# A change to a kernel

A Trainium2 kernel in raw Bass. Each change is traced through the code before it is run; then its result is given, and at the end why.

## The inputs

From the reference program:

~~~python
kernel_name = 'mk_macaron_d2_jaxref_r8_0a67de'
~~~

The reference program's inputs, by name, type and shape:

~~~text
L0_attn_hidden_states: float32 [16, 256, 256]
L0_attn_Wq: float32 [256, 1024]
L0_attn_Wk: float32 [256, 1024]
L0_attn_Wv: float32 [256, 2048]
L0_attn_Wg: float32 [256, 2048]
L0_attn_Ws: float32 [256, 1024]
L0_attn_Wo: float32 [2048, 256]
L0_attn_g_norm_weight: float32 [128]
L0_ffn_gate_w: float32 [64, 256]
L0_ffn_w_gate: float32 [64, 256, 128]
L0_ffn_w_up: float32 [64, 256, 128]
L0_ffn_w_down: float32 [64, 128, 256]
L1_attn_Wi: float32 [256, 256]
L1_attn_Wf: float32 [256, 256]
L1_attn_Wg: float32 [256, 256]
L1_attn_Wo: float32 [256, 256]
L1_attn_gnorm_w: float32 [256]
L1_ffn_lut: float32 [16]
L1_ffn_gate_idx: int32 [688, 256]
L1_ffn_up_idx: int32 [688, 256]
L1_ffn_down_idx: int32 [256, 688]
~~~

## The kernel

This version passes the check below. Parts that the changes do not touch are left out, as marked.

~~~python
import itertools
from contextlib import ExitStack
import concourse.bass as bass
from concourse import mybir
F32 = mybir.dt.float32
F32R = mybir.dt.float32r
U32 = mybir.dt.uint32
I32 = mybir.dt.int32
ALU = mybir.AluOpType
ACT = mybir.ActivationFunctionType
AX = mybir.AxisListType
P = 128
D = 256
DC = D // P
B, T = 16, 256
# ... lines 16 to 18 left out
H, DK, DV, M = 16, 64, 128, 64
INTER = 688
NLUT = 16
FT = -(-INTER // P)
FLAST = INTER - (FT - 1) * P
WIDE = DC * H * DV
LCOL = INTER * D // (P * B)
PIECE = 2048
# ... lines 27 to 31 left out
UP_AT = 64
# ... lines 33 to 59 left out
    engine.nop(nofuse=True)
def flat_rows(matrix):
    return matrix.rearrange("a b -> (a b)").rearrange("(p c) -> p c", p=P)
def constants(nc, mem):
    c = {
        "ident": mem.sb("ident", [P, P]),
        "causal": mem.sb("causal", [P, 3, P]),
        "minus_half": mem.sb("minus_half", [P, 8]),
        "earlier": mem.sb("earlier", [P, P]),
# ... lines 69 to 76 left out
    with nc.Block(no_gpsimd_drain=True) as block:
        @block.gpsimd
        def _(pool):
# ... lines 80 to 91 left out
            for k in range(4):
                own = slice(32 * k, 32 * k + 32)
# ... lines 94 to 110 left out
def moe_router(nc, cst, tag, past, x_src, gate_w, rows, fresh, slot_tok, counts, behind=()):
# ... lines 112 to 115 left out
    S = 3
    ZFIRST = 5
    NG = E // 4
    NB = 6
    TRIPLES = (range(0, 3), range(3, 6), range(6, 8), range(8, 11), range(11, 14), range(14, 16))
    with ExitStack() as ctx:
# ... lines 122 to 153 left out
        bank = [mem.ps(f"bank{k}", [P, 512]) for k in range(NB)]
# ... lines 155 to 205 left out
        with nc.Block(no_gpsimd_drain=True) as block:
# ... lines 207 to 324 left out
            def _(dve):
# ... lines 326 to 359 left out
                for j in range(NJ):
# ... lines 361 to 369 left out
                    for u in range(2):
                        dve.wait_ge(maskT[u], j + 1)
                        at = slice((2 * j + u) * P, (2 * j + u + 1) * P)
                        nc.vector.tensor_tensor_scan(cum[:, at], cst["causal"][:, 1, :], psM[u][:, :], 0.0,
                                                     ALU.mult, ALU.add).then_inc(keyed[u], 1)
# ... lines 375 to 380 left out
                for half in range(2):
                    own = slice(half * (NG // 2), (half + 1) * (NG // 2))
                    nc.vector.tensor_tensor(out=reached[:, own, :], in0=cst["slot_row"][:, :].unsqueeze(1).to_broadcast([P, NG // 2, CAP]),
                                            in1=local[:, own, P + 1].unsqueeze(2).to_broadcast([P, NG // 2, CAP]),
                                            op=ALU.is_ge).then_inc(reached_ok, 1)
                    dve.wait_ge(reached_ok, half + 1)
                    for g in range(own.start, own.stop):
                        nc.vector.scalar_tensor_tensor(out=holds[:, g, :], in0=cst["slot_row"][:, :], scalar=passed[:, g:g + 1],
                                                       in1=reached[:, g, :], op0=ALU.is_lt, op1=ALU.mult).then_inc(holds_ok, 1)
                for k in itertools.filterfalse(by_sign, range(4 * len(TRIPLES))):
# ... lines 391 to 395 left out
                    for r in range(n):
                        e = 4 * (first + r) + e4
                        under_slot = nc.vector.scalar_tensor_tensor(out=under[:, rank(k) % 2, r, :], in0=ps[:, r, 0:P], scalar=cst["slot_col"][:, 0:1],
                                                                    in1=cst["causal"][:, 1, :], op0=ALU.is_le, op1=ALU.mult,
# ... lines 400 to 405 left out
                for signed in (by_four[:, 0:split, 1], by_four[:, :, 3]):
                    nc.vector.tensor_scalar(signed, signed, 0.5, float(P // 2), ALU.mult, ALU.add).then_inc(halved, 1)
                nc.vector.tensor_scalar(fill[:, :], tbase[:, :], 0.0, cst["slot_pad"][:, 0:1], ALU.is_equal, ALU.mult).then_inc(filled, 1)
# ... lines 409 to 416 left out
            def _(pe):
                def turn(j):
                    for u in range(2):
# ... lines 420 to 422 left out
                        for h in range(2):
                            for c in range(DC):
                                nc.tensor.transpose(psT[u][:, c, h * P:(h + 1) * P], row[:, j, u, h, c * P:(c + 1) * P],
                                                    cst["ident"][:, :]).then_inc(turned[u], 1)
                def score(j):
                    for u in range(2):
# ... lines 429 to 431 left out
                        for h in range(2):
                            for c in range(DC):
                                mm = nc.tensor.matmul(psL[u][:, h, :], lnT[:, u, c, h * P:(h + 1) * P], gwT[:, c, :],
                                                      start=(c == 0), stop=(c == DC - 1))
                            mm.then_inc(logits[u], 1)
                def occupy(n):
                    for k in range(n):
                        nc.tensor.transpose(psF[:, :], cst["ident"][:, :], cst["ident"][:, :])
                pe.wait_ge(gw_here, 16)
                for c in range(DC):
                    nc.tensor.transpose(psG[:, c, :], gw_in[:, c * P:(c + 1) * P], cst["ident"][0:E, 0:E]).then_inc(gw_turned, 1)
# ... lines 443 to 448 left out
                for j in range(NJ):
                    for u in range(2):
# ... lines 451 to 453 left out
                        nc.tensor.transpose(psM[u][:, :], chosen[:, u, :, :].rearrange("p h e -> p (h e)"),
                                            cst["ident"][:, :]).then_inc(maskT[u], 1)
# ... lines 456 to 463 left out
                nc.tensor.matmul(psG[:, 0, 0:NG], cst["earlier"][:, :], local[:, :, P - 1], start=True, stop=True).then_inc(lo_ps, 1)
                for u in range(2):
                    pe.wait_ge(keyed[u], NJ)
                for k in range(4 * len(TRIPLES)):
# ... lines 468 to 472 left out
                    own = slice(32 * e4, 32 * e4 + 32)
                    for r in range(n):
                        mm = nc.tensor.matmul(ps[:, r, :], holds[own, first + r, :], local[own, first + r, 0:P + 1], start=True, stop=True)
                    mm.then_inc(picked[by_sign(k)], 1)
# ... lines 477 to 480 left out
def moe_experts(nc, cst, tag, past, rows, w_gate, w_up, w_down, slot_tok, stream_a, stream_b, pool_dma, run, wide=None, scales_here=None, turns=None):
    U = 8
    V = 8
    W = 4
    AHEAD = 6
    with ExitStack() as ctx:
# ... lines 487 to 523 left out
        def half_of(h):
            piece = pieces[h // 2]
            at = slice((h % 2) * (PIECE // 2), (h % 2 + 1) * (PIECE // 2))
            return piece["raw"][:, at], piece["high"][:, at], piece["low"][:, at], piece["scale"]
        wgv = w_gate.rearrange("e (c p) f -> e p c f", p=P)
        wuv = w_up.rearrange("e (c p) f -> e p c f", p=P)
        with nc.Block(no_gpsimd_drain=True) as block:
# ... lines 531 to 565 left out
            def _(pe):
                def rows_turned(e):
# ... lines 568 to 571 left out
                    for c in range(DC):
                        nc.tensor.transpose(psX[u][:, c, :], xg[:, e % U, c * P:(c + 1) * P], cst["ident"][:, :]).then_inc(turned[u], 1)
                def hidden(e):
# ... lines 575 to 579 left out
                    for g, w in enumerate((wg, wu)):
                        for c in range(DC):
                            mm = nc.tensor.matmul(psH[u][:, g, :], w[:, e % V, c, :], xgT[:, u, c, :],
                                                  start=(c == 0), stop=(c == DC - 1))
                        mm.then_inc(hid[u], 1)
# ... lines 585 to 590 left out
                def turn_group(k):
# ... lines 592 to 595 left out
                    at = 0
                    for src in srcs:
                        rows, cols = src.shape
                        mm = nc.tensor.transpose(psW[k % 2][0:cols, at:at + rows], src, cst["ident"][0:rows, 0:rows])
                        at += rows
                    mm.then_inc(raw_turned, 1)
# ... lines 602 to 647 left out
            def _(dve):
                def low_part(h):
# ... lines 650 to 653 left out
                    else:
                        dve.wait_ge(scales_here, 16 * 2)
                        nc.vector.scalar_tensor_tensor(out=low, in0=raw, scalar=scale, in1=high, op0=ALU.mult,
                                                       op1=ALU.subtract).then_inc(piece_low, 1)
                def weighted(e):
# ... lines 659 to 662 left out
                    nc.vector.tensor_scalar(y[:, e % W, :], psY[u][:, :], xg[:, k, D + e:D + e + 1], 0.5, ALU.mult, ALU.mult).then_inc(y_ok[u], 1)
# ... lines 664 to 671 left out
                for e in range(E):
# ... lines 673 to 676 left out
                    nc.vector.tensor_tensor(out=hT[:, u, :], in0=psH[u][:, 1, :], in1=sil[:, u, :],
                                            op=ALU.mult).then_inc(gated[u], 1)
# ... lines 679 to 696 left out
def attention(nc, cst, w, tag, past, stream_a, stream_b, x_out, second, zero_row, indices, looked_up):
    HQ = 4
    QPB = H // HQ
    TT = T // P
    NH = HQ // 2
    N = QPB * B
    with ExitStack() as ctx:
# ... lines 704 to 711 left out
        lnT = mem.sb("lnT", [P, 2, DC, T], F32R)
        qT = mem.sb("qT", [P, NH, T])
        kT = mem.sb("kT", [P, NH, T])
        em = mem.sb("em", [P, TT, HQ * M])
        emT = mem.sb("emT", [P, NH, T])
        v = mem.sb("v", [P, 2, TT, HQ * DV])
# ... lines 718 to 724 stand in the diff
        mxs = mem.sb("mxs", [P, TT * HQ])
        sm = mem.sb("sm", [P, TT * HQ])
        es = mem.sb("es", [P, TT * HQ])
        pzT = mem.sb("pzT", [P, NH, T])
        ss = mem.sb("ss", [P, TT * HQ])
        ms = mem.sb("ms", [P, TT * HQ])
        orstd = mem.sb("orstd", [P, TT, HQ])
        o1 = mem.sb("o1", [P, TT, HQ * DV])
        o2 = o1
        oT = mem.sb("oT", [P, 2, HQ, T], F32R)
        index = mem.sb("index", [P, 3, LCOL], I32)
        pick = mem.sb("pick", [P, 3, LCOL])
        found = mem.sb("found", [P, 3, LCOL])
        psA = [mem.ps(f"psA{k}", [P, 512]) for k in range(2)]
        psB = [mem.ps(f"psB{k}", [P, 512]) for k in range(2)]
        psC = [mem.ps(f"psC{k}", [P, 512]) for k in range(2)]
# ... lines 741 to 755 stand in the diff
        bv = stream_b[0:NTOK, :].rearrange("(b t p) d -> b p t d", t=TT, p=P)
        ov = x_out[0:NTOK, :].rearrange("(b t p) d -> b p t d", t=TT, p=P)
        def over_slots(stat):
# ... lines 759 to 764 stand in the diff
                def load(b):
                    if b > 0:
                        sp.wait_ge(xacc_ok, b)
                        sp.wait_ge(ln_ps, b)
                    sp.dma_start(xab[:, 0, :, :], av[b]).then_inc(x_here, 16)
                    sp.dma_start(xab[:, 1, :, :], bv[b]).then_inc(x_here, 16)
# ... lines 771 to 782 left out
                for b in range(B):
                    if b + 1 < B:
                        load(b + 1)
                    for t in range(TT):
                        at = (TT * b + t) * P
                        sp.dma_start(second[at:at + P, :], zero_row).then_inc(zeroed, 16)
# ... lines 789 to 798 left out
            def _(pool):
# ... lines 800 to 802 left out
                def rstd_of_stream(b):
# ... lines 804 to 806 left out
                    nc.gpsimd.tensor_tensor(out=rstd[:, :], in0=ve[:, :], in1=cst["minus_half"][:, 0:TT], op=ALU.pow).then_inc(rstd_ok, 1)
# ... lines 808 to 812 left out
                def look_up(b, codes):
                    for c in codes:
                        if c == 0:
# ... lines 816 to 819 left out
                            nc.gpsimd.tensor_scalar(found[:, :, :], index[:, :, :], 0.0, w["lut"][:, 0:1],
                                                    ALU.is_equal, ALU.mult).then_inc(looked, 1)
                        else:
                            pool.wait_ge(looked, NLUT * b + c)
                            nc.gpsimd.tensor_scalar(pick[:, :, :], index[:, :, :], float(c), w["lut"][:, c:c + 1],
                                                    ALU.is_equal, ALU.mult).then_inc(picked, 1)
# ... lines 826 to 832 left out
                for n in range(N):
# ... lines 834 to 842 left out
                    nc.gpsimd.tensor_tensor(out=flat(orstd[:, :, :]), in0=ms[:, :], in1=cst["minus_half"][:, 0:TT * HQ], op=ALU.pow).then_inc(orstd_ok, 1)
                    pool.wait_ge(orstd_ok, n + 1)
                    pool.wait_ge(o1_ok, TT * n + TT)
                    for a in range(NH):
                        part = o1[:, :, :].rearrange("p t (h v) -> p t h v", v=DV)[:, :, 2 * a:2 * a + 2, :]
                        nc.gpsimd.tensor_tensor(out=part, in0=part, in1=orstd[:, :, 2 * a:2 * a + 2].unsqueeze(3).to_broadcast([P, TT, 2, DV]),
                                                op=ALU.mult).then_inc(o2_ok, 1)
            @block.scalar
            def _(act):
                def copy(out, in_, done, scale=1.0):
                    nc.scalar.activation(out, in_, ACT.Copy, scale=scale).then_inc(done, 1)
                def high_of_stream(b):
# ... lines 855 to 857 left out
                    copy(lnT[:, 0, :, :].rearrange("p c t -> p (c t)"), psC[0], lnTh_ok)
                def value(m, t):
                    act.wait_ge(v_ps, TT * m + t + 1)
                    copy(v[:, m % 2, t, :], psA[m % 2], v_ok)
                def query(m):
                    act.wait_ge(q_ps, m + 1)
                    copy(flat(qT[:, :, :]), psA[1 - m % 2], q_ok, scale=DK ** -0.5)
                def key(m):
                    act.wait_ge(k_ps, m + 1)
                    copy(flat(kT[:, :, :]), psA[m % 2], k_ok)
                def exp_s(m):
                    act.wait_ge(sc_ok, m + 1)
                    nc.scalar.activation(em[:, :, :], em[:, :, :], ACT.Exp).then_inc(em_ok, 1)
# ... lines 871 to 878 stand in the diff
                    act.wait_ge(g_ps, TT * m + t + 1)
                    nc.scalar.activation(tg[:, t, :], psA[(1 - m % 2) if t == 0 else m % 2], ACT.Tanh, scale=0.5).then_inc(th_ok, 1)
                def high_of_output(n):
                    for a in range(NH):
                        act.wait_ge(ot_ps, NH * n + a + 1)
                        copy(oT[:, 0, 2 * a:2 * a + 2, :].rearrange("p a t -> p (a t)"), psD[:, a, :], oth_ok)
# ... lines 885 to 888 left out
                query(0)
                key(0)
                turned_exps(0)
                gate_tanh(0, 0)
                gate_tanh(0, 1)
                for n in range(N):
# ... lines 895 to 900 stand in the diff
                    nc.scalar.activation(ez, ez, ACT.Exp).then_inc(pe_ok, 1)
                    if ahead:
                        query(n + 1)
                    if n > 0:
                        high_of_output(n - 1)
                    if ahead:
                        key(n + 1)
# ... lines 908 to 919 stand in the diff
                high_of_output(N - 1)
            @block.vector
            def _(dve):
                def moments_of_stream(b):
                    dve.wait_ge(xs_ok, b + 1)
                    for t in range(TT):
# ... lines 926 to 929 left out
                def normalise_stream(b):
                    dve.wait_ge(rstd_ok, b + 1)
                    for t in range(TT):
                        nc.vector.tensor_scalar(ln[:, t, :], xs[:, t, :], mv[:, t, 0:1], rstd[:, t:t + 1],
                                                ALU.subtract, ALU.mult).then_inc(ln_ok, 1)
# ... lines 935 to 938 left out
                def low_of_output(n):
                    for a in range(NH):
                        dve.wait_ge(oth_ok, NH * n + a + 1)
                        nc.vector.tensor_tensor(out=oT[:, 1, 2 * a:2 * a + 2, :].rearrange("p a t -> p (a t)"), in0=psD[:, a, :],
                                                in1=oT[:, 0, 2 * a:2 * a + 2, :].rearrange("p a t -> p (a t)"),
                                                op=ALU.subtract).then_inc(otl_ok, 1)
                def add_output(n):
                    dve.wait_ge(out_ps, n + 1)
                    dve.wait_ge(xacc_ok, n // QPB + 1)
                    if n > 0:
                        dve.wait_ge(acc_ok, n)
                    nc.vector.tensor_tensor(out=xacc[:, :, :].rearrange("p t d -> p (t d)"), in0=psC[0],
                                            in1=xacc[:, :, :].rearrange("p t d -> p (t d)"), op=ALU.add).then_inc(acc_ok, 1)
# ... lines 952 to 968 stand in the diff
                    nc.vector.tensor_tensor_scan(rz[:, a, :], cst["causal"][:, 1, 0:1].to_broadcast([P, T]), part, 0.0, ALU.mult, ALU.add).then_inc(scan_ok, 1)
                def invert(m, a):
                    dve.wait_ge(scan_ok, NH * m + a + 1)
                    nc.vector.reciprocal(rz[:, a, :], rz[:, a, :]).then_inc(rz_ok, 1)
                def squares(n):
                    dve.wait_ge(sq_ok, TT * n + TT)
                    nc.vector.reduce_sum(ss[:, :], sq.rearrange("p (s v) -> p s v", v=DV), axis=AX.X).then_inc(ss_ok, 1)
                    dve.wait_ge(ss_ok, n + 1)
                    dve.wait_ge(es_ok, n + 1)
                    nc.vector.scalar_tensor_tensor(out=ms[:, :], in0=ss[:, :], scalar=4.0 / DV, in1=es[:, :],
                                                   op0=ALU.mult, op1=ALU.add).then_inc(ms_ok, 1)
                moments_of_stream(0)
                normalise_stream(0)
                low_of_stream(0)
                clip(0)
                for a in range(NH):
                    running_sum(0, a)
                for a in range(NH):
# ... lines 987 to 993 stand in the diff
                    dve.wait_ge(ok_ps, n + 1)
                    dve.wait_ge(rz_ok, NH * n + NH)
                    nc.vector.tensor_tensor(out=flat(okn), in0=psC[0], in1=flat(rz[:, :, :]), op=ALU.mult).then_inc(okn_ok, 1)
                    if ahead:
                        clip(n + 1)
                    dve.wait_ge(okb_ps, n + 1)
                    nc.vector.reduce_max(mxs[:, :], psC[1].rearrange("p (s m) -> p s m", m=M), axis=AX.X).then_inc(mx_ok, 1)
                    dve.wait_ge(mx_ok, n + 1)
                    nc.vector.tensor_tensor(out=ez, in0=psC[1].rearrange("p (s m) -> p s m", m=M), in1=over_slots(mxs),
                                            op=ALU.subtract).then_inc(sub_ok, 1)
                    dve.wait_ge(pe_ok, n + 1)
                    nc.vector.reduce_sum(sm[:, :], ez, axis=AX.X).then_inc(sm_ok, 1)
                    dve.wait_ge(sm_ok, n + 1)
                    nc.vector.scalar_tensor_tensor(out=es[:, :], in0=sm[:, :], scalar=4.0 * EPS, in1=sm[:, :],
                                                   op0=ALU.mult, op1=ALU.mult).then_inc(es_ok, 1)
                    if q == 2 and b + 1 < B:
                        normalise_stream(b + 1)
                    if q == 1 and b + 1 < B:
                        moments_of_stream(b + 1)
                    dve.wait_ge(ezt_ps, n + 1)
# ... lines 1014 to 1020 stand in the diff
                        running_sum(n + 1, 1)
                        invert(n + 1, 0)
# ... lines 1023 to 1032 stand in the diff
                        gate(n + 1, 1)
# ... lines 1034 to 1040 stand in the diff
            @block.tensor
            def _(pe):
                ident = cst["ident"][:, :]
                def turn_stream(b):
                    pe.wait_ge(ln_ok, TT * b + TT)
                    if b > 0:
                        pe.wait_ge(pzt_ok, QPB * b - 1)
                    for t in range(TT):
                        for c in range(DC):
                            mm = nc.tensor.transpose(psC[0][:, c * T + t * P:c * T + (t + 1) * P], ln[:, t, c * P:(c + 1) * P], ident)
                    mm.then_inc(ln_ps, 1)
                def project(name, dst, m, t, width, ready):
                    at_col = m % QPB * width
                    for c in range(DC):
                        mm = split_matmul(nc, dst, [lnT[:, part, c, t * P:(t + 1) * P] for part in range(2)],
                                          [w[name][part][:, c, at_col:at_col + width] for part in range(2)],
                                          c == 0, c == DC - 1)
                    if ready is not None:
                        mm.then_inc(ready, 1)
                def project_turned(name, dst, m, ready):
                    for a in range(NH):
                        col = (m % QPB * NH + a) * 2 * DK
                        for c in range(DC):
                            mm = split_matmul(nc, dst[:, a * T:(a + 1) * T], [w[name][part][:, c, col:col + 2 * DK] for part in range(2)],
                                              [lnT[:, part, c, :] for part in range(2)], c == 0, c == DC - 1)
                    mm.then_inc(ready, 1)
                def value(m, t):
# ... lines 1068 to 1071 left out
                    else:
                        pe.wait_ge(v_ok, TT * m + 1)
                    project("v", psA[m % 2], m, t, HQ * DV, v_ps)
                def slots(m):
                    if m > 0:
                        pe.wait_ge(tg_ok, TT * m)
                    bank = psA[1 - m % 2]
                    project("s", bank[:, 0:HQ * M], m, 0, HQ * M, None)
                    project("s", bank[:, HQ * M:2 * HQ * M], m, 1, HQ * M, s_ps)
# ... lines 1081 to 1083 left out
                def key(m):
                    pe.wait_ge(v_ok, TT * m + 2)
                    project_turned("k", psA[m % 2], m, k_ps)
                def gate(m, t):
                    if t == 0:
                        pe.wait_ge(q_ok, m + 1)
                    else:
                        pe.wait_ge(k_ok, m + 1)
                    project("g", psA[(1 - m % 2) if t == 0 else m % 2], m, t, HQ * DV, g_ps)
                def turn_exps(m):
                    pe.wait_ge(em_ok, m + 1)
                    for t in range(TT):
# ... lines 1096 to 1125 stand in the diff
                    for a in range(NH):
                        pe.wait_ge(at_ok, HQ * n + 2 * a + 2)
                        for i, (t, j) in enumerate(((0, 0), (1, 0), (1, 1))):
                            for h in (2 * a, 2 * a + 1):
                                r = (h % 2) * M
                                mm = nc.tensor.matmul(psC[0][r:r + M, a * T + t * P:a * T + (t + 1) * P], em[:, j, h * M:(h + 1) * M],
                                                      at[:, h, i * P:(i + 1) * P], start=(j == 0), stop=(j == t))
                    mm.then_inc(ok_ps, 1)
                def turn_back(n):
                    pe.wait_ge(okn_ok, n + 1)
                    pe.wait_ge(et_ok, n + 1)
                    for t in range(TT):
                        for a in range(NH):
                            mm = nc.tensor.transpose(psC[1][:, t * HQ * M + a * P:t * HQ * M + (a + 1) * P], okn[:, a, t * P:(t + 1) * P], ident)
                    mm.then_inc(okb_ps, 1)
                def turn_weights(n):
                    pe.wait_ge(pe_ok, n + 1)
                    for t in range(TT):
                        for a in range(NH):
                            mm = nc.tensor.transpose(psC[0][:, a * T + t * P:a * T + (t + 1) * P],
# ... lines 1146 to 1160 stand in the diff
                        for h in (2 * a, 2 * a + 1):
                            for t in range(TT):
                                mm = nc.tensor.transpose(psD[:, a, (h % 2) * T + t * P:(h % 2) * T + (t + 1) * P],
                                                         o2[:, t, h * DV:(h + 1) * DV], ident)
                        mm.then_inc(ot_ps, 1)
                def output(n):
                    pe.wait_ge(otl_ok, NH * n + NH)
                    for t in range(TT):
                        for h in range(HQ):
                            mm = split_matmul(nc, psC[0][:, t * D:(t + 1) * D], [oT[:, part, h, t * P:(t + 1) * P] for part in range(2)],
                                              [w["o"][part][:, n % QPB * HQ + h, :] for part in range(2)], h == 0, h == HQ - 1)
                    mm.then_inc(out_ps, 1)
# ... lines 1173 to 1178 left out
                turn_exps(0)
                gate(0, 0)
                gate(0, 1)
                scores_a(0)
                for n in range(N):
                    ahead = n + 1 < N
# ... lines 1185 to 1190 stand in the diff
                    if ahead:
                        value(n + 1, 1)
                        query(n + 1)
                    turn_weights(n)
                    if ahead:
                        turn_exps(n + 1)
                    if n > 0:
                        turn_output(n - 1)
# ... lines 1199 to 1204 stand in the diff
                            turn_stream((n + 1) // QPB + 1)
                        gate(n + 1, 1)
                    over_j(n)
                    if n > 0:
                        pe.wait_ge(lnTl_ok, min((n + 1) // QPB + (2 if (n + 1) % QPB == QPB - 1 else 1), B))
                        output(n - 1)
                    if ahead:
# ... lines 1212 to 1217 left out
def gate_up_groups(w_gu, wguT):
    groups = []
    for c in range(DC):
        cols = slice(c * P, (c + 1) * P)
        whole = [w_gu[k][:, f, cols] for k in range(2) for f in range(FT - 1)]
        tails = [w_gu[0][0:FLAST, FT - 1, cols], w_gu[1][0:UP_AT - FLAST, FT - 1, cols], w_gu[1][0:FLAST, FT - 1, cols]]
        for first in range(0, len(whole), 4):
            srcs = whole[first:first + 4]
            at, end = first * P, (first + len(srcs)) * P
            if end == TAIL:
                srcs, end = srcs + tails, GUW
            groups.append((wguT[:, 0, c, at:end], wguT[:, 1, c, at:end], srcs, 0))
# ... lines 1230 to 1250 left out
def split_matmul(nc, out, lhs, rhs, first, last):
    nc.tensor.matmul(out, lhs[0], rhs[0], start=first, stop=False)
    nc.tensor.matmul(out, lhs[0], rhs[1], start=False, stop=False)
    return nc.tensor.matmul(out, lhs[1], rhs[0], start=False, stop=last)
def closing(nc, cst, tag, past, sources, x_out, wguT, wdT, whT, woT, norm_w):
# ... lines 1256 to 1258 left out
    SEQ = W // T
    with ExitStack() as ctx:
# ... lines 1261 to 1275 left out
        tf, ti, tg, gate, rest, ai, ag, o, osq, pT = (
            mem.sb(n, [P, DC, W]) for n in "tf ti tg gate rest ai ag o osq pT".split())
# ... lines 1278 to 1300 left out
        def rows_of(f):
            return slice(0, P) if f < FT - 1 else slice(UP_AT, UP_AT + FLAST)
        def high_rows(f):
            return slice(0, P if f < FT - 1 else FLAST)
# ... lines 1305 to 1308 left out
        def flat(a):
            return a.rearrange("p c t -> p (c t)")
        with nc.Block() as block:
            @block.sync
            def _(sp):
                def load_first():
                    for k in range(2):
                        half = slice(2 * k, 2 * k + 2)
# ... lines 1317 to 1341 left out
            def _(pool):
# ... lines 1343 to 1345 left out
                def norm(stage, m):
# ... lines 1347 to 1351 left out
                    nc.gpsimd.tensor_tensor(out=rstd[:, stage, :], in0=ve[:, stage, :], in1=cst["minus_half"][:, 0:G],
                                            op=ALU.pow).then_inc(rstd_ok[stage], 1)
                def gates(m):
                    pool.wait_ge(tf_ok, DC * m + DC)
                    pool.wait_ge(o_ok, DC * SEQ * m)
                    nc.gpsimd.tensor_scalar(gate[:, :, :], tf[:, :, :], 0.5, 0.5, ALU.mult, ALU.add).then_inc(gate_ok, 1)
                    nc.gpsimd.tensor_scalar(rest[:, :, :], tf[:, :, :], -0.25, 0.25, ALU.mult, ALU.add).then_inc(rest_ok, 1)
                def values(m):
                    pool.wait_ge(rest_ok, m + 1)
                    pool.wait_ge(ai_ok, DC * m + DC)
                    nc.gpsimd.tensor_tensor(out=rest[:, :, :], in0=ai[:, :, :], in1=rest[:, :, :], op=ALU.mult).then_inc(val_ok, 1)
# ... lines 1363 to 1365 left out
                def norm_of_scan(m):
# ... lines 1367 to 1369 left out
                    nc.gpsimd.tensor_tensor(out=orstd[:, :], in0=ms[:, :], in1=cst["minus_half"][:, 0:G], op=ALU.pow).then_inc(orstd_ok, 1)
# ... lines 1371 to 1373 left out
                nc.gpsimd.tensor_scalar(nwh[:, :], nw[:, :], 0.5, None, ALU.mult).then_inc(nw_ok, 1)
# ... lines 1375 to 1389 left out
            def _(act):
# ... lines 1391 to 1394 left out
                def silu(stage, m, f):
                    act.wait_ge(gate_ps[stage], FT * m + f + 1)
                    bank = pair[ffn_pair(stage, f)][0]
                    nc.scalar.activation(sil[rows_of(f), stage // 2, f % 2, :], bank[0:rows_of(f).stop - rows_of(f).start, :],
# ... lines 1399 to 1403 left out
                def tanhs(m):
# ... lines 1405 to 1407 left out
                    for k, dst, ready, done in ((0, tf, f_ps, tf_ok), (1, ti, i_ps, ti_ok), (0, tg, g_ps, tg_ok)):
                        for c in range(DC):
                            act.wait_ge(ready, DC * m + c + 1)
                            nc.scalar.activation(dst[:, c, :], pair[k][c], ACT.Tanh, scale=0.5).then_inc(done, 1)
                def squares(m):
                    for c in range(DC):
# ... lines 1414 to 1416 left out
                        nc.scalar.activation(osq[:, c, :], o[:, c, :], ACT.Square).then_inc(osq_ok, 1)
                nc.scalar.activation(hT[32:UP_AT, 0, FT - 1, :].rearrange("p (g t) -> p g t", t=P),
                                     cst["ident"][32:UP_AT, :].unsqueeze(1).to_broadcast([UP_AT - 32, G, P]), ACT.Copy,
# ... lines 1420 to 1452 left out
            def _(dve):
                def add_first():
                    for k in range(2):
                        half = slice(2 * k, 2 * k + 2)
# ... lines 1457 to 1471 left out
                def normalise(stage, m):
# ... lines 1473 to 1475 left out
                    for g in range(G):
                        nc.vector.tensor_scalar(ln[:, stage, g, :], x_of[stage][:, m % 2, g, :], mv[:, stage, g, 0:1],
                                                rstd[:, stage, g:g + 1], ALU.subtract, ALU.mult).then_inc(ln_ok[stage], 1)
# ... lines 1479 to 1483 left out
                def gated(stage, m, f):
# ... lines 1485 to 1490 left out
                    bank = pair[ffn_pair(stage, f)][1 if f < FT - 1 else 0]
                    nc.vector.tensor_tensor(out=hs[to, stage // 2, f % 2, :], in0=bank[n, :], in1=sil[n, stage // 2, f % 2, :],
                                            op=ALU.mult).then_inc(h_ok[stage], 1)
# ... lines 1494 to 1499 left out
                def result(stage, m, k):
# ... lines 1501 to 1510 left out
                    nc.vector.scalar_tensor_tensor(out=out.rearrange("p g d -> p (g d)"), in0=psY[k], scalar=0.5,
                                                   in1=x_of[stage][:, m % 2, 2 * k:2 * k + 2, :].rearrange("p g d -> p (g d)"),
                                                   op0=ALU.mult, op1=ALU.add).then_inc(res_ok[stage], 1)
                def gate_inputs(m):
                    for k, t, a, ready, free, done in ((1, ti, ai, ti_ok, val_ok, ai_ok), (0, tg, ag, tg_ok, pT_ok, ag_ok)):
                        if m > 0:
                            dve.wait_ge(free, m if k == 1 else DC * m)
                        for c in range(DC):
                            dve.wait_ge(ready, DC * m + c + 1)
                            nc.vector.scalar_tensor_tensor(out=a[:, c, :], in0=t[:, c, :], scalar=1.0, in1=pair[k][c],
                                                           op0=ALU.add, op1=ALU.mult).then_inc(done, 1)
                def scans(m):
# ... lines 1523 to 1527 left out
                    for c in range(DC):
                        for b in range(SEQ):
                            at = slice(b * T, (b + 1) * T)
                            nc.vector.tensor_tensor_scan(o[:, c, at], gate[:, c, at], rest[:, c, at], 0.0, ALU.mult, ALU.add).then_inc(o_ok, 1)
                def weighted(m):
# ... lines 1533 to 1536 left out
                    for c in range(DC):
                        nc.vector.scalar_tensor_tensor(out=pT[:, c, :], in0=ag[:, c, :], scalar=nwh[:, c:c + 1], in1=o[:, c, :],
                                                       op0=ALU.mult, op1=ALU.mult).then_inc(pT_ok, 1)
                def mean_square(m):
                    dve.wait_ge(ss_ps, m + 1)
                    nc.vector.tensor_scalar(ms[:, :], psT[0][:, 0:G], 1.0 / D, EPS, ALU.mult, ALU.add).then_inc(ms_ok, 1)
                def mixed(m, k):
# ... lines 1544 to 1546 left out
                    for g in (2 * k, 2 * k + 1):
                        dve.wait_ge(out_ps, 2 * m + g // 2 + 1)
                        nc.vector.scalar_tensor_tensor(out=x3[:, m % 2, g, :], in0=psY[g // 2][:, (g % 2) * D:(g % 2 + 1) * D],
                                                       scalar=orstd[:, g:g + 1], in1=x2[:, m % 2, g, :],
                                                       op0=ALU.mult, op1=ALU.add).then_inc(res_ok[MID], 1)
# ... lines 1552 to 1556 left out
                for i in range(U + 3):
                    first, mid, last, done = unit(i, 0), unit(i, 1), unit(i, 2), unit(i, 3)
# ... lines 1559 to 1606 left out
            def _(pe):
# ... lines 1608 to 1614 left out
                def turn(stage, m, sums):
# ... lines 1616 to 1618 left out
                    for c in range(DC):
                        for g in range(G):
                            mm = nc.tensor.transpose(psT[c][:, g * P:(g + 1) * P], ln[:, stage, g, c * P:(c + 1) * P], cst["ident"][:, :])
                    mm.then_inc(ln_ps[stage], 1)
                def product(dst, weights, stage, ready):
                    for c in range(DC):
                        mm = split_matmul(nc, dst, [weights(part, c) for part in range(2)],
                                          [lnT[:, stage, part, c, :] for part in range(2)], c == 0, c == DC - 1)
                    mm.then_inc(ready, 1)
                def gate_up(stage, m, f):
                    banks = pair[ffn_pair(stage, f)]
# ... lines 1630 to 1636 left out
                def down(stage, m, k):
                    pe.wait_ge(h_lo[stage], FT * m + FT - 1)
                    for g in (2 * k, 2 * k + 1):
# ... lines 1640 to 1646 left out
                        for part in range(2):
                            mm = nc.tensor.matmul(dst, hT[0:UP_AT + FLAST, 0, FT - 1, g * P:(g + 1) * P],
# ... lines 1649 to 1653 left out
                def sums(m):
                    pe.wait_ge(osum_ok, m + 1)
                    psT_free(m)
                    for g in range(G):
                        mm = nc.tensor.matmul(psT[0][:, g:g + 1], osq[:, 0, g * P:(g + 1) * P], cst["causal"][:, 1, 0:1],
                                              start=True, stop=True)
                    mm.then_inc(ss_ps, 1)
                def mix(m):
                    pe.wait_ge(pT_ok, DC * m + DC)
                    for k in range(2):
                        for g in (2 * k, 2 * k + 1):
                            for c in range(DC):
                                mm = nc.tensor.matmul(psY[k][:, (g % 2) * D:(g % 2 + 1) * D], pT[:, c, g * P:(g + 1) * P], woT[:, c, :],
# ... lines 1667 to 1725 left out
def macaron(nc, x, Wq, Wk, Wv, Wg, Ws, Wo, g_norm, gate_w, w_gate, w_up, w_down,
            Wi1, Wf1, Wg1, Wo1, gnorm1, lut, gate_idx, up_idx, down_idx, out):
    rows = nc.dram_tensor("rows", [NTOK + P, ROW], F32, kind="Internal").ap()
# ... lines 1729 to 1735 left out
    with ExitStack() as ctx:
# ... lines 1737 to 1739 left out
        cst = constants(nc, mem)
        with ExitStack() as inner:
# ... lines 1742 to 1749 left out
            for name, src in (("q", Wq), ("k", Wk), ("s", Ws), ("v", Wv), ("g", Wg), ("o", Wo)):
# ... lines 1751 to 1753 left out
                for r in range(cut):
                    at = slice(r * PIECE, (r + 1) * PIECE)
# ... lines 1756 to 1816 left out
~~~

## The check

Each version is built for the chip and then run in the instruction-level simulator with its race detector on. The run must end, and the outputs must be finite and agree with the reference within bounds. A version can fail by a data race, a semaphore race, a deadlock, NaN or inf, wrong values, a read of memory that it has not written, or a refusal by the build. The simulator fills memory that was never written with NaN and refuses most reads of bytes that still belong to an earlier tile.

## Change 1, to the kernel above

~~~diff
--- before.py
+++ after.py
@@ -718,7 +718,8 @@
         tg = mem.sb("tg", [P, TT, HQ * DV])
         rz = mem.sb("rz", [P, NH, T])
         at = mem.sb("at", [P, HQ, 3 * P])
-        bt = at
+        bt = at.rearrange("p h i -> p (h i)")[:, 0:HQ * T].rearrange("p (q s i) -> p q s i", q=2, i=P)
+        state = at.rearrange("p h i -> p (h i)")[:, HQ * T:HQ * T + NH * DV].rearrange("p (a v) -> p a v", a=NH)
         sq = mem.sb("sq", [P, TT * HQ * DV])
         okn = sq[:, 0:NH * T].rearrange("p (a t) -> p a t", a=NH)
         ez = sq[:, NH * T:2 * NH * T].rearrange("p (s m) -> p s m", m=M)
@@ -741,15 +742,15 @@
         psD = mem.ps("psD", [P, 2, 512])
         psO = [psD[:, k, :] for k in range(2)]
         first_banks = psB + [psC[1], psO[0]]
-        second_banks = psB + psO
+        psS = psB[0][:, 0:NH * DV]
         names = ("x_here x_out_done xs_ok xacc_ok stats moments shifted rstd_ok ln_ok ln_ps lnTh_ok lnTl_ok "
                  "v_ps v_ok q_ps q_ok k_ps k_ok g_ps th_ok tg_ok s_ps sc_ok em_ok scan_ok rz_ok et_ps et_ok "
-                 "at_ps at_ok ok_ps okn_ok okb_ps mx_ok sub_ok pe_ok sm_ok es_ok ezt_ps pzt_ok bt_ps bt_ok "
+                 "at_ps at_ok ok_ps st_ps st_ok okn_ok okb_ps mx_ok sub_ok pe_ok sm_ok es_ok ezt_ps pzt_ok bt_ps bt_ok "
                  "ov_ps sq_ok ss_ok ms_ok orstd_ok o1_ok o2_ok ot_ps oth_ok otl_ok out_ps acc_ok "
                  "index_here picked looked looked_out zeroed")
         (x_here, x_out_done, xs_ok, xacc_ok, stats, moments, shifted, rstd_ok, ln_ok, ln_ps, lnTh_ok, lnTl_ok,
          v_ps, v_ok, q_ps, q_ok, k_ps, k_ok, g_ps, th_ok, tg_ok, s_ps, sc_ok, em_ok, scan_ok, rz_ok, et_ps, et_ok,
-         at_ps, at_ok, ok_ps, okn_ok, okb_ps, mx_ok, sub_ok, pe_ok, sm_ok, es_ok, ezt_ps, pzt_ok, bt_ps, bt_ok,
+         at_ps, at_ok, ok_ps, st_ps, st_ok, okn_ok, okb_ps, mx_ok, sub_ok, pe_ok, sm_ok, es_ok, ezt_ps, pzt_ok, bt_ps, bt_ok,
          ov_ps, sq_ok, ss_ok, ms_ok, orstd_ok, o1_ok, o2_ok, ot_ps, oth_ok, otl_ok, out_ps, acc_ok,
          index_here, picked, looked, looked_out, zeroed) = (mem.sem(n) for n in names.split())
         av = stream_a[0:NTOK, :].rearrange("(b t p) d -> b p t d", t=TT, p=P)
@@ -759,6 +760,10 @@
             return stat[:, :].unsqueeze(2).to_broadcast([P, TT * HQ, M])
         def flat(a):
             return a.rearrange("p a b -> p (a b)")
+        def of_parity(p, heads):
+            return heads.rearrange("p (s q v) -> p s q v", q=2, v=DV)[:, :, p, :]
+        def read_out(p):
+            return psD[:, p, :].rearrange("p (s v) -> p s v", v=DV)
         with nc.Block(no_gpsimd_drain=True) as block:
             @block.sync
             def _(sp):
@@ -871,8 +876,11 @@
                 def turned_exps(m):
                     act.wait_ge(scan_ok, NH * m + NH)
                     if m > 0:
-                        act.wait_ge(bt_ps, HQ * m)
+                        act.wait_ge(bt_ps, 2 * m)
                     copy(flat(emT[:, :, :]), psC[1], et_ok)
+                def state_copy(n):
+                    act.wait_ge(st_ps, n + 1)
+                    copy(flat(state), psS, st_ok)
                 def gate_tanh(m, t):
                     if m > 0:
                         act.wait_ge(o1_ok, TT * m)
@@ -895,6 +903,8 @@
                     ahead = n + 1 < N
                     if ahead:
                         value(n + 1, 0)
+                    state_copy(n)
+                    if ahead:
                         exp_s(n + 1)
                         value(n + 1, 1)
                     act.wait_ge(sub_ok, n + 1)
@@ -908,12 +918,12 @@
                         turned_exps(n + 1)
                         if (n + 1) % QPB == QPB - 1 and n + 2 < N:
                             high_of_stream((n + 1) // QPB + 1)
-                    for t in range(TT):
-                        if t == 0:
-                            act.wait_ge(ov_ps, n + 1)
+                    for p in range(2):
+                        if p == 0:
+                            act.wait_ge(ov_ps, 2 * n + 1)
                         else:
-                            act.wait_ge(o1_ok, TT * n + 1)
-                        nc.scalar.activation(sq[:, t * HQ * DV:(t + 1) * HQ * DV], psD[:, t, :], ACT.Square).then_inc(sq_ok, 1)
+                            act.wait_ge(o1_ok, 2 * n + 1)
+                        nc.scalar.activation(of_parity(p, sq), read_out(p), ACT.Square).then_inc(sq_ok, 1)
                     if ahead:
                         gate_tanh(n + 1, 0)
                         gate_tanh(n + 1, 1)
@@ -952,17 +962,23 @@
                 def clip(m):
                     dve.wait_ge(s_ps, m + 1)
                     nc.vector.tensor_scalar(flat(em[:, :, :]), psA[1 - m % 2], -32.0, 32.0, ALU.max, ALU.min).then_inc(sc_ok, 1)
-                def masked(n, ps_ready, done, banks):
+                def masked_first(m):
                     for h in range(HQ):
-                        dve.wait_ge(ps_ready, HQ * n + h + 1)
-                        nc.vector.tensor_tensor(out=at[:, h, :], in0=banks[h][:, 0:3 * P],
-                                                in1=cst["causal"][:, :, :].rearrange("p a i -> p (a i)"), op=ALU.mult).then_inc(done, 1)
+                        dve.wait_ge(at_ps, HQ * m + h + 1)
+                        nc.vector.tensor_tensor(out=at[:, h, :], in0=first_banks[h][:, 0:3 * P],
+                                                in1=cst["causal"][:, :, :].rearrange("p a i -> p (a i)"), op=ALU.mult).then_inc(at_ok, 1)
+                def masked_second(n):
+                    for p in range(2):
+                        dve.wait_ge(bt_ps, 2 * n + p + 1)
+                        nc.vector.tensor_tensor(out=bt[:, p, :, :], in0=psB[p].rearrange("p (s i) -> p s i", i=P),
+                                                in1=cst["causal"][:, 0, :].unsqueeze(1).to_broadcast([P, HQ, P]), op=ALU.mult).then_inc(bt_ok, 1)
                 def gate(m, t):
                     dve.wait_ge(th_ok, TT * m + t + 1)
                     nc.vector.scalar_tensor_tensor(out=tg[:, t, :], in0=tg[:, t, :], scalar=1.0, in1=psA[(1 - m % 2) if t == 0 else m % 2],
                                                    op0=ALU.add, op1=ALU.mult).then_inc(tg_ok, 1)
-                def gated_output(n, t):
-                    nc.vector.tensor_tensor(out=o1[:, t, :], in0=psD[:, t, :], in1=tg[:, t, :], op=ALU.mult).then_inc(o1_ok, 1)
+                def gated_output(n, p):
+                    nc.vector.tensor_tensor(out=of_parity(p, flat(o1[:, :, :])), in0=read_out(p), in1=of_parity(p, flat(tg[:, :, :])),
+                                            op=ALU.mult).then_inc(o1_ok, 1)
                 def running_sum(m, a):
                     dve.wait_ge(et_ps, m + 1)
                     part = psC[1][:, a * T:(a + 1) * T]
@@ -987,7 +1003,7 @@
                     invert(0, a)
                 gate(0, 0)
                 gate(0, 1)
-                masked(0, at_ps, at_ok, first_banks)
+                masked_first(0)
                 for n in range(N):
                     b, q = divmod(n, QPB)
                     ahead = n + 1 < N
@@ -1014,7 +1030,7 @@
                     nc.vector.tensor_tensor(out=flat(pzT[:, :, :]), in0=psC[0], in1=flat(rz[:, :, :]), op=ALU.mult).then_inc(pzt_ok, 1)
                     if n > 0:
                         low_of_output(n - 1)
-                    masked(n, bt_ps, bt_ok, second_banks)
+                    masked_second(n)
                     if ahead:
                         dve.wait_ge(pzt_ok, n + 1)
                         running_sum(n + 1, 0)
@@ -1023,10 +1039,10 @@
                         if (n + 1) % QPB == QPB - 1 and n + 2 < N:
                             low_of_stream((n + 1) // QPB + 1)
                         invert(n + 1, 1)
-                    dve.wait_ge(ov_ps, n + 1)
+                    dve.wait_ge(ov_ps, 2 * n + 2)
                     dve.wait_ge(tg_ok, TT * n + TT)
                     gated_output(n, 1)
-                    dve.wait_ge(sq_ok, TT * n + 1)
+                    dve.wait_ge(sq_ok, 2 * n + 1)
                     gated_output(n, 0)
                     if ahead:
                         gate(n + 1, 0)
@@ -1034,7 +1050,7 @@
                     if n > 0:
                         add_output(n - 1)
                     if ahead:
-                        masked(n + 1, at_ps, at_ok, first_banks)
+                        masked_first(n + 1)
                     squares(n)
                 low_of_output(N - 1)
                 add_output(N - 1)
@@ -1096,30 +1112,47 @@
                         for a in range(NH):
                             mm = nc.tensor.transpose(psC[1][:, a * T + t * P:a * T + (t + 1) * P], em[:, t, a * P:(a + 1) * P], ident)
                     mm.then_inc(et_ps, 1)
-                def causal_scores(lhs, rhs, h, bank, ready):
-                    a, r = h // 2, (h % 2) * DK
-                    nc.tensor.matmul(bank[:, 0:2 * P], lhs[r:r + DK, a, 0:P], rhs[r:r + DK, a, 0:T], start=True, stop=True)
-                    nc.tensor.matmul(bank[:, 2 * P:3 * P], lhs[r:r + DK, a, P:T], rhs[r:r + DK, a, P:T],
-                                     start=True, stop=True).then_inc(ready, 1)
                 def scores_a(m):
                     pe.wait_ge(k_ok, m + 1)
                     pe.wait_ge(q_ok, m + 1)
                     pe.wait_ge(et_ok, m + 1)
                     if m > 0:
-                        pe.wait_ge(bt_ok, HQ * (m - 1) + 2)
+                        pe.wait_ge(bt_ok, 2 * m)
                     for h in range(HQ):
                         if h == 3 and m > 0:
                             pe.wait_ge(o1_ok, TT * m)
                             pe.wait_ge(sq_ok, TT * m)
-                        causal_scores(kT, qT, h, first_banks[h], at_ps)
+                        bank, a, r = first_banks[h], h // 2, (h % 2) * DK
+                        nc.tensor.matmul(bank[:, 0:2 * P], kT[r:r + DK, a, 0:P], qT[r:r + DK, a, 0:T], start=True, stop=True)
+                        nc.tensor.matmul(bank[:, 2 * P:3 * P], kT[r:r + DK, a, P:T], qT[r:r + DK, a, P:T],
+                                         start=True, stop=True).then_inc(at_ps, 1)
+                def state_of_slots(n):
+                    for a in range(NH):
+                        for p in range(2):
+                            h, r = 2 * a + p, p * M
+                            mm = nc.tensor.matmul(psS[r:r + M, a * DV:(a + 1) * DV], em[:, 0, h * M:(h + 1) * M],
+                                                  v[:, n % 2, 0, h * DV:(h + 1) * DV], start=True, stop=True)
+                    mm.then_inc(st_ps, 1)
                 def scores_b(n):
                     pe.wait_ge(pzt_ok, n + 1)
                     pe.wait_ge(et_ok, n + 1)
-                    pe.wait_ge(at_ok, HQ * n + 2)
-                    for h in range(HQ):
-                        if h == 2 and n > 0:
-                            pe.wait_ge(otl_ok, NH * n)
-                        causal_scores(emT, pzT, h, second_banks[h], bt_ps)
+                    pe.wait_ge(st_ok, n + 1)
+                    for a in range(NH):
+                        for t in range(TT):
+                            for p in range(2):
+                                r, own = p * M, slice(t * P, (t + 1) * P)
+                                mm = nc.tensor.matmul(psB[p][:, (a * TT + t) * P:(a * TT + t + 1) * P], emT[r:r + M, a, own], pzT[r:r + M, a, own],
+                                                      start=True, stop=True)
+                                if a == NH - 1 and t == TT - 1:
+                                    mm.then_inc(bt_ps, 1)
+                def state_read(n):
+                    if n > 0:
+                        pe.wait_ge(otl_ok, NH * n)
+                    for a in range(NH):
+                        for p in range(2):
+                            r = p * M
+                            nc.tensor.matmul(psD[:, p, (NH + a) * DV:(NH + a + 1) * DV], pzT[r:r + M, a, P:T], state[r:r + M, a, :],
+                                             start=(a == 0), stop=False, skip_group_check=True)
                 def slots_read(n):
                     if n > 1:
                         pe.wait_ge(acc_ok, n - 1)
@@ -1146,15 +1179,14 @@
                                                      ez[:, t * HQ + 2 * a:t * HQ + 2 * a + 2, :].rearrange("p h m -> p (h m)"), ident)
                     mm.then_inc(ezt_ps, 1)
                 def over_j(n):
-                    if n > 0:
-                        pe.wait_ge(otl_ok, NH * n)
-                    pe.wait_ge(v_ok, TT * n + TT)
-                    pe.wait_ge(bt_ok, HQ * n + HQ)
-                    for h in range(HQ):
-                        for i, (t, j) in enumerate(((0, 0), (1, 0), (1, 1))):
-                            mm = nc.tensor.matmul(psD[:, t, h * DV:(h + 1) * DV], bt[:, h, i * P:(i + 1) * P],
-                                                  v[:, n % 2, j, h * DV:(h + 1) * DV], start=(j == 0), stop=(j == t))
-                    mm.then_inc(ov_ps, 1)
+                    for p in range(2):
+                        pe.wait_ge(bt_ok, 2 * n + p + 1)
+                        for a in range(NH):
+                            for t in range(TT):
+                                h = 2 * a + p
+                                mm = nc.tensor.matmul(psD[:, p, (t * NH + a) * DV:(t * NH + a + 1) * DV], bt[:, p, a * TT + t, :],
+                                                      v[:, n % 2, t, h * DV:(h + 1) * DV], start=False, stop=True, skip_group_check=True)
+                        mm.then_inc(ov_ps, 1)
                 def turn_output(n):
                     for a in range(NH):
                         pe.wait_ge(o2_ok, NH * n + a + 1)
@@ -1185,6 +1217,7 @@
                     if ahead:
                         value(n + 1, 0)
                     slots_read(n)
+                    state_of_slots(n)
                     if ahead:
                         slots(n + 1)
                     turn_back(n)
@@ -1199,6 +1232,7 @@
                     if ahead:
                         key(n + 1)
                     scores_b(n)
+                    state_read(n)
                     if ahead:
                         gate(n + 1, 0)
                         if (n + 1) % QPB == QPB - 1 and n + 2 < N:
~~~

### Trace

1. The hunks, in order.
 - Buffers: `bt` becomes columns 0..1023 of `at` (view [P,2,4,128]). `state` becomes columns 1024..1279 (view [P,2,128]).
 - PSUM and semaphores: `second_banks` goes, `psS` is columns 0..255 of `psB[0]`, and `st_ps` and `st_ok` are added.
 - Helpers: `of_parity` and `read_out`.
 - ACT: `turned_exps` waits for `bt_ps` 2m; `state_copy` is new; the squares go by parity.
 - DVE: `masked_first`, `masked_second`, `gated_output` by parity, and a new `ov_ps` count, with the `sq_ok` count rewritten at the same value.
 - PE: `scores_a` is inlined with `bt_ok` 2m; `state_of_slots`, `scores_b`, `state_read` and `over_j` are new or rewritten, as are the call sites.

2. Space and views. `at` has HQ*3P = 1536 floats per partition, and 1024 + 256 = 1280 fit. For `bt`, 1024 = 2*4*128, so s runs 0..3. In both name lists `st_ps st_ok` stand after `ok_ps`, so the unpacking agrees.

3. Is the arithmetic equal to the old one? The old blocks were (t,j) = (0,0), (1,0), (1,1). The diagonal blocks remain: `emT[r:r+M, a, own]` against `pzT[r:r+M, a, own]` gives [j,i] at column (a*TT+t)*P of `psB[p]`.
 - `masked_second` multiplies by `causal[:, 0, :]`, the mask the old code put on block (0,0). The same triangle fits (1,1).
 - Block (1,0) becomes pz(t=1) times the sum over j in block 0 of em*v. `state_of_slots` forms `em[:, 0, h*M..]`.T @ `v[:, n%2, 0, h*DV..]` at rows p*M, columns a*DV. `state_read` uses `pzT[r:r+M, a, P:T]`, K=64, M=128. This is the same product, reassociated, provided the middle mask is ones; `causal[:, 1, :]` serves elsewhere as the ones multiplier of running sums.

4. Output layout. `over_j` writes `psD[:, p]` at chunk t*NH+a, and `state_read` at NH+a, which is t=1. `of_parity(p, ...)` selects chunk 2s+p with s = t*NH+a, which is 4t+2a+p = t*HQ+h. That matches `o1`, `tg` and `sq`, and the per-(t,h) sum in `squares`.

5. Does accumulation in `psD` survive the written bits? The Trainium skill's PSUM page states that `first_mm` clears bits over the whole bank on the written quadrants, and that a matmul without it overwrites where the bit is clear.
 - For each p, `start=(a == 0)` clears bank p on all 128 partitions and writes columns 256..383.
 - a=1 finds clear bits at 384..511 and overwrites.
 - `over_j` t=0 finds 0..255 clear and overwrites; t=1 finds bits set and adds.
 - Between the two, PE does `gate(n+1, ·)` into psA and perhaps `turn_stream` into psC[0]. Neither is psD, so the bits stay.

6. Row tiles. With K=64 at r=0 and r=64, can two row tiles meet in one bank? In `scores_b` row tile p writes only `psB[p]`; in `state_read` it writes only `psD[:, p]`. `state_of_slots` has K=128 and differs only in output partitions. No meeting is found among the new matmuls; head 3 of `scores_a` (r=64) also writes `psD` bank 0, but `slots_read`'s `at_ok` wait and the waits before head 3 order it against `state_read`.

7. psB[0] as `psS`. Its last content is head 0 of `scores_a(n)`, read by `masked_first(n)`. `slots_read(n)` waits for `at_ok` HQ*n+2a+2, so 4n+4 by a=1, and precedes `state_of_slots` on PE. ACT then copies after `st_ps` n+1. `scores_b` rewrites the bank only after `st_ok` n+1. The removed `at_ok` wait is covered for psB[1] by the same `slots_read` wait.

8. `state` overlaps `at` heads 2 and 3. Could ACT overwrite them while `slots_read` still reads? The TensorE page states matmuls complete in program order, so `st_ps` from the later matmul comes after those reads. `masked_second(n)` writes columns 0..1023 after DVE waited for `ok_ps` n+1. `masked_first(n+1)` overwrites `state` and `bt`, but DVE has already waited for `ov_ps` 2n+2, past `state_read` and both parities. This closes.

9. `em` and `v` as new operands. `state_of_slots(n)` has no wait of its own.
 - `clip(n+1)` overwrites `em` after `s_ps`, which `slots(n+1)` raises; that stands after `state_of_slots(n)` on PE.
 - `v(n)`: `key(m)` on PE waits for `v_ok` TT*m+2 before `k_ps`, and `scores_a(n)` waits for `k_ok` n+1, so both halves are written. That also covers the wait dropped from `over_j`.
 - ACT rewrites slot (n-1)%2 at n+1: the preceding `gate_tanh(n, 0)` waited for `o1_ok` 2n, reached only after DVE's wait `ov_ps` 2n, so `over_j(n-1)` is finished.

10. Counts.
 - n=0: `bt_ps` 1, 2; `bt_ok` 1, 2; `ov_ps` 1, 2; `sq_ok` 1, 2; `o1_ok` 1, 2.
 - n=7: `masked_second` waits for 15, 16; ACT waits for `ov_ps` 15, then `o1_ok` 15.
 - n=63 (last): 127, 128. `turned_exps(n+1)` waits for 2n+2 and `scores_a(n+1)` waits for `bt_ok` 2n+2, both reachable. Each of these semaphores has one incrementing engine, with increments in issue order.

11. The readers of psD. ACT squares bank 0 at `ov_ps` 2n+1 while PE may write bank 1, a different bank. DVE reads bank 1 after 2n+2. ACT reads bank 1 after `o1_ok` 2n+1, when DVE has finished there. DVE reads bank 0 after `sq_ok` 2n+1, when ACT has finished there. No same-bank pair overlaps. `state_read` waits for `otl_ok` NH*n, so the old transposed outputs have been read by ACT and DVE. At n=0 bank 0 held head 3's scores, covered by `at_ok` 4.

12. `sq` by parity now has p=0 writing chunks 4 and 6, which lie in `ez`. Does someone still read `ez`? `turn_weights(n)` precedes `over_j` on PE. DVE's `sm` reduction was waited for by `sm_ok` n+1 before `masked_second`, whose `bt_ok` gates `over_j`. ACT's `ov_ps` 2n+1 is later than both.

13. Deadlock. ACT now waits for `st_ps` n+1 before `exp_s(n+1)`. PE reaches it through `value(n+1, 0)`, `slots_read(n)` and `state_of_slots(n)`. These need `masked_first(n)` and older work, not `exp_s(n+1)`. `scores_b(n)` needs `st_ok` n+1, which ACT gives early. At n=63 `state_copy` stands outside `if ahead`, so it still runs. DVE's `running_sum(n+1)` follows `masked_second(n)`, before ACT's `turned_exps(n+1)`: the chain is forward.

14. Legality. `masked_second`, `gated_output` and the squares take at most one PSUM tensor input. Matmul outputs stay in one bank and operands share start rows 0 or 64. The tail lines of PE's block are left out; nothing printed conflicts with them.

15. Weighing. No fault was found. The riskiest new access is the `start=False` accumulation in `over_j` over `state_read`; `start=(a == 0)` per bank, with no psD write between, closes it. Next is `state` laid over `at`, closed by `act.wait_ge(st_ps, n + 1)` and `dve.wait_ge(ov_ps, 2 * n + 2)`. The forecast is a pass, with the remaining doubt in left-out lines and the group checking.

Verdict before the run: it passes the check (chance of passing: 88 in 100).

### Result

The version passed the check. It also gave the right result on a Trainium2 chip.

## Why change 1 passed

A near version failed with a data race:

~~~text
PsumBankConflict: PSUM bank conflict (core 0): DVE READ(a_psD) and the earlier Activation READ(a_psD) both use PSUM bank 6, partitions 0-31, and nothing orders them: the earlier instruction is Activation instruction #278 and engine DVE is only synchronized with Activation instructions through #276.
Prior Instruction I-5949 : ACT Activation wait:S[a_ov_ps]>=1 out=[dt.float32@a_sq_set:[[1024, 128], [128, 2], [256, 2], [1, 128]]] in=[dt.float32@a_psD_set:[[1024, 128], [512, 2], [1, 256]], 0, 1, 0] func=ActivationFunctionType.Square  update:S[a_sq_ok]++1
[cut]
~~~

From that version to this one:

~~~diff
--- before.py
+++ after.py
@@ -761,8 +761,8 @@
         def flat(a):
             return a.rearrange("p a b -> p (a b)")
-        def read_out(t):
-            return psD[:, :, t * NH * DV:(t + 1) * NH * DV].rearrange("p q (a v) -> p q a v", a=NH)
-        def by_parity(heads):
-            return heads.rearrange("p (a q v) -> p q a v", q=2, v=DV)
+        def of_parity(p, heads):
+            return heads.rearrange("p (s q v) -> p s q v", q=2, v=DV)[:, :, p, :]
+        def read_out(p):
+            return psD[:, p, :].rearrange("p (s v) -> p s v", v=DV)
         with nc.Block(no_gpsimd_drain=True) as block:
             @block.sync
@@ -919,10 +919,10 @@
                         if (n + 1) % QPB == QPB - 1 and n + 2 < N:
                             high_of_stream((n + 1) // QPB + 1)
-                    for t in range(TT):
-                        if t == 0:
-                            act.wait_ge(ov_ps, n + 1)
+                    for p in range(2):
+                        if p == 0:
+                            act.wait_ge(ov_ps, 2 * n + 1)
                         else:
-                            act.wait_ge(o1_ok, TT * n + 1)
-                        nc.scalar.activation(by_parity(sq[:, t * HQ * DV:(t + 1) * HQ * DV]), read_out(t), ACT.Square).then_inc(sq_ok, 1)
+                            act.wait_ge(o1_ok, 2 * n + 1)
+                        nc.scalar.activation(of_parity(p, sq), read_out(p), ACT.Square).then_inc(sq_ok, 1)
                     if ahead:
                         gate_tanh(n + 1, 0)
@@ -977,6 +977,7 @@
                     nc.vector.scalar_tensor_tensor(out=tg[:, t, :], in0=tg[:, t, :], scalar=1.0, in1=psA[(1 - m % 2) if t == 0 else m % 2],
                                                    op0=ALU.add, op1=ALU.mult).then_inc(tg_ok, 1)
-                def gated_output(n, t):
-                    nc.vector.tensor_tensor(out=by_parity(o1[:, t, :]), in0=read_out(t), in1=by_parity(tg[:, t, :]), op=ALU.mult).then_inc(o1_ok, 1)
+                def gated_output(n, p):
+                    nc.vector.tensor_tensor(out=of_parity(p, flat(o1[:, :, :])), in0=read_out(p), in1=of_parity(p, flat(tg[:, :, :])),
+                                            op=ALU.mult).then_inc(o1_ok, 1)
                 def running_sum(m, a):
                     dve.wait_ge(et_ps, m + 1)
@@ -1039,8 +1040,8 @@
                             low_of_stream((n + 1) // QPB + 1)
                         invert(n + 1, 1)
-                    dve.wait_ge(ov_ps, n + 1)
+                    dve.wait_ge(ov_ps, 2 * n + 2)
                     dve.wait_ge(tg_ok, TT * n + TT)
                     gated_output(n, 1)
-                    dve.wait_ge(sq_ok, TT * n + 1)
+                    dve.wait_ge(sq_ok, 2 * n + 1)
                     gated_output(n, 0)
                     if ahead:
@@ -1186,5 +1187,5 @@
                                 mm = nc.tensor.matmul(psD[:, p, (t * NH + a) * DV:(t * NH + a + 1) * DV], bt[:, p, a * TT + t, :],
                                                       v[:, n % 2, t, h * DV:(h + 1) * DV], start=False, stop=True, skip_group_check=True)
-                    mm.then_inc(ov_ps, 1)
+                        mm.then_inc(ov_ps, 1)
                 def turn_output(n):
                     for a in range(NH):
~~~

The place that could most easily break is the pair of readers of `psD`. ScalarE squares it and VectorE gates it at the same time. The PSUM page of the Trainium skill states the rule: two engines on one bank × quadrant collide, reads against reads included.

`read_out(p)` is `psD[:, p, :]`, so each read stays in one bank. ACT squares bank 0 while DVE's `gated_output(n, 1)` reads bank 1. Then `act.wait_ge(o1_ok, 2 * n + 1)` lets ACT into bank 1 after DVE, and `dve.wait_ge(sq_ok, 2 * n + 1)` lets DVE into bank 0 after ACT.

The near version kept the waits' pattern but split the reads by t. `psD[:, :, t * NH * DV:(t + 1) * NH * DV]` takes half of both banks. The message shows it: the ACT input has `[512, 2], [1, 256]`, two banks of 256 columns. With `wait:S[a_ov_ps]>=1` it is the t=0 square of n=0. The unordered DVE read is likely `gated_output(0, 1)`, which waited only for `ov_ps` and `tg_ok`. Disjoint columns do not help.

The accumulation is also sound: `start=(a == 0)` clears each `psD` bank once, and `over_j` uses `start=False`.

The trace in hindsight. The forecast was right. Step 11 decided it: at each moment ACT and DVE read different `psD` banks, and the two crossed waits order each swap.

Recounted: step 2's 1024 + 256 = 1280 of 1536 columns, and step 10's 127 and 128 at n=63, are right.

Step 3 rested on the contents of `causal`, whose filling is left out; the matching outputs settle that its masks fit. The pass also settles step 15's doubts about left-out lines and the group checking, and the chip run gave the right result.

To carry over. When two engines read a PSUM tensor in turns, check that slices which nothing orders lie in different banks or quadrants: unordered reads of disjoint columns of a shared bank × quadrant still conflict.
